# Gated cross-attention followed by a two-choice mixture of experts with shared expert

A Trainium2 kernel in raw Bass, and a series of changes to it. Each change is traced through the code, then its result is given.

The kernel runs cross-attention and then a mixture of experts in phases, and each phase is a block in which every engine has its own program ordered only by semaphores. In `mix`, 16 steps of 512 tokens pass through five `row` buffers: the sync engine loads x1, the scalar engine normalises, the tensor engine scores, ranks and runs the shared expert, and the vector engine chooses two experts and fills tail columns 1 to 3, column 0 being the GpSimd engine's. The GpSimd engine then scatters each finished row of 516 values into `c.rows1` at its slot and raises `scattered[G % NX]` by 64 per step. `blank_tails` fills the 128 rows beside each expert's last token with `c.blank`, and `passes` waits for `blanked1` before it loads tiles of 128 rows from `c.rows1`. A first round of expert passes sends rows on to `c.rows0`, and a second round sends the results to `out`.

## The inputs

The reference program's inputs, by name, type and shape:

~~~text
x: float32 [32, 256, 256]
ctx_768: float32 [32, 77, 192]
g_xattn: float32 [1]
g_ffn: float32 [1]
L0_xattn_Wq: float32 [256, 512]
L0_xattn_Wk: float32 [192, 512]
L0_xattn_Wv: float32 [192, 512]
L0_xattn_Wout: float32 [512, 256]
L0_xattn_bout: float32 [256]
L0_ffn_Wg: float32 [16, 256]
L0_ffn_W1: float32 [16, 256, 256]
L0_ffn_W2: float32 [16, 128, 256]
L0_ffn_Ws1: float32 [256, 512]
L0_ffn_Ws2: float32 [256, 256]
~~~

## The kernel

This version passes the check below. Parts that the changes do not touch are left out, as marked.

~~~python
from contextlib import ExitStack
from itertools import islice
import concourse.bass as bass
from concourse import mybir
ALU = mybir.AluOpType
ACT = mybir.ActivationFunctionType
AX = mybir.AxisListType
F32 = mybir.dt.float32
F32R = mybir.dt.float32r
BF16 = mybir.dt.bfloat16
I32 = mybir.dt.int32
P = 128
B, N, D = 32, 256, 256
CK, CD = 77, 192
H, DH = 8, 64
INNER = H * DH
E, HID = 16, 128
HS = 2 * HID
T = B * N
TILES = T // P
DC = D // P
GB = 4
GROUPS = B // GB
GK = GB * CK
HK = H * CK
HALF = HK // 2
CHOICES = 2
SLOT_TILES = TILES + E
PAIRS = SLOT_TILES // 2
ROW = 2 * D + 4
WHALF = DC * D + D
WROW = 2 * WHALF
FAR = 1 << 20
REGION = T + 2 * P
SLOT_ROWS = E // 2 * REGION
ROWS = SLOT_ROWS + P
LN_EPS = 1e-5
SCALE = DH ** -0.5
MPAR = DC * GB * HK
KP = 96
def wait(eng, sem, value):
    if not isinstance(value, int) or value > 0:
        eng.wait_ge(sem, value)
def f32(ap):
    return ap.bitcast(F32)
def products(nc, out, pairs, start=True, stop=True):
    last = None
    for n, (lh, ll, rh, rl) in enumerate(pairs):
        nc.tensor.matmul(out, lh, rh, start=start and n == 0, stop=False)
        nc.tensor.matmul(out, lh, rl, start=False, stop=False)
        last = nc.tensor.matmul(out, ll, rh, start=False, stop=stop and n == len(pairs) - 1)
    return last
# ... lines 53 to 57 left out
def allocator(nc, ctx):
    def sb(name, shape, dt=F32):
        return ctx.enter_context(nc.sbuf_tensor(name, shape, dt))
    def ps(name, shape):
        return ctx.enter_context(nc.psum_tensor(name, shape, F32))
    def sem(name):
        return ctx.enter_context(nc.semaphore(name))
    return sb, ps, sem
def rstd_steps(nc, v, stats, mean, rstd, var, chain, root_ready, root_done):
    step = [0]
    def link(ins):
        step[0] += 1
        ins.then_inc(chain, 1)
        v.wait_ge(chain, step[0])
# ... lines 72 to 111 left out
def load_group(sp, c, a, g):
    sp.dma_start(a.ctx_raw[:, 0, :], c.ctxT[0:P, bass.ds(g * GK, GK)]).then_inc(a.ctx_in, 16)
    for first in (0, CD - P):
        sp.dma_start(a.ctx_raw[first:first + CD - P, 1, :], c.ctxT[P:CD, bass.ds(g * GK, GK)]).then_inc(a.ctx_in, 16)
def load_x_side(sp, c, a, b, par):
    sp.dma_start(a.xT_raw[par][:, :, :],
                 c.xT[:, bass.ds(b * N, N)].rearrange("(c p) n -> p c n", p=P)).then_inc(a.xT_in[par], 16)
    sp.dma_start(a.ctxb_raw[par][:, 0, :], c.ctxT[0:P, bass.ds(b * CK, CK)]).then_inc(a.ctxb_in[par], 16)
    for first in (0, CD - P):
        sp.dma_start(a.ctxb_raw[par][first:first + CD - P, 1, :], c.ctxT[P:CD, bass.ds(b * CK, CK)]
                     ).then_inc(a.ctxb_in[par], 16)
def load_x(sp, c, a, b, par):
    sp.dma_start(a.x_tok[par][:, :, :], c.x[bass.ds(b * N, N), :].rearrange("(i p) d -> p i d", p=P)
                 ).then_inc(a.x_in[par], 16)
def high(nc, out, source, done):
    nc.scalar.activation(out, source, ACT.Copy).then_inc(done, 1)
def low(nc, lo, hi, source, done):
    nc.vector.tensor_tensor(lo, source, f32(hi), ALU.subtract).then_inc(done, 1)
def high_group(nc, act, a, g):
    act.wait_ge(a.ctx_in, 48 * (g + 1))
# ... lines 132 to 187 left out
def prepare(nc, c, a):
    XB = 3
    with ExitStack() as ctx:
# ... lines 191 to 211 left out
        with nc.Block() as block:
            @block.sync
            def _(sp):
                sp.dma_start(wk_raw[:, 0, :], c.Wk[0:P, :]).then_inc(wk_in, 16)
                for first in (0, CD - P):
                    sp.dma_start(wk_raw[first:first + CD - P, 1, :], c.Wk[P:CD, :]).then_inc(wk_in, 16)
                load_group(sp, c, a, 0)
                sp.dma_start(wq_raw[:, :, :], c.WqT.rearrange("(q p) d -> p q d", p=P)).then_inc(wq_in, 16)
                sp.dma_start(gates[:, 0:1], c.g_xattn.broadcast_to((P, 1))).then_inc(gates_in, 16)
                sp.dma_start(gates[:, 1:2], c.g_ffn.broadcast_to((P, 1))).then_inc(gates_in, 16)
                sp.dma_start(c.bias[:, :], c.bout.broadcast_to((P, D))).then_inc(gates_in, 16)
                for n in range(TILES // 4):
                    if n >= XB:
                        sp.wait_ge(stats_done, 4 * (n - XB + 1))
                    sp.dma_start(xs[n % XB][:, :, :], c.x[n * 512:(n + 1) * 512, :].rearrange("(i p) d -> p i d", p=P)
                                 ).then_inc(x_in[n % XB], 16)
                    if n == 1:
                        sp.dma_start(wv_raw[:, 0, :], c.Wv[0:P, :]).then_inc(wvo_in, 16)
                        for first in (0, CD - P):
                            sp.dma_start(wv_raw[first:first + CD - P, 1, :], c.Wv[P:CD, :]).then_inc(wvo_in, 16)
                        sp.dma_start(wo_raw[:, :, :], c.Wout.rearrange("(q p) n -> p q n", p=P)).then_inc(wvo_in, 16)
                    if n == XB:
                        sp.wait_ge(a.ctx_split, 1)
                        load_group(sp, c, a, 1)
                        load_x_side(sp, c, a, 0, 0)
                        load_x_side(sp, c, a, 1, 1)
                        load_x(sp, c, a, 0, 0)
            @block.gpsimd
            def _(pool):
                for w in (c.wq_hi, c.wq_lo):
                    nc.gpsimd.memset(f32(w[:, :, :]), 0.0).then_inc(zeroed, 1)
                pool.wait_ge(wk_hi_done, 1)
                nc.gpsimd.tensor_tensor(c.wk_lo[:, :, :], wk_raw[:, :, :], f32(c.wk_hi[:, :, :]),
                                        ALU.subtract).then_inc(wk_lo_done, 1)
                split_group(nc, pool, a, 0)
                nc.gpsimd.memset(c.ident[:, :], 0.0).then_inc(ident_done, 1)
                pool.wait_ge(ident_done, 1)
                nc.gpsimd.affine_select(out=c.ident[:, :], in_=c.ident[:, :], compare_op=ALU.not_equal, fill=1.0,
                                        base=0, pattern=[[-1, P]], channel_multiplier=1).then_inc(ident_done, 1)
                for w in (*a.PT, *a.V):
                    nc.gpsimd.memset(f32(w[:]), 0.0).then_inc(zeroed, 1)
                nc.gpsimd.memset(c.blank[:, 0:2 * D], 0.0).then_inc(c.blank_made, 1)
                nc.gpsimd.memset(c.blank[:, 2 * D:2 * D + 2].bitcast(I32), FAR).then_inc(c.blank_made, 1)
                nc.gpsimd.memset(c.blank[:, 2 * D + 2:], 0.0).then_inc(c.blank_made, 1)
                pool.wait_ge(w_hi, 1)
                nc.gpsimd.tensor_tensor(c.wv_lo[:, :, :], wv_raw[:, :, :], f32(c.wv_hi[:, :, :]), ALU.subtract)
                pool.wait_ge(w_hi, 2)
                nc.gpsimd.tensor_tensor(c.wo_lo[:, :, :], wo_raw[:, :, :], f32(c.wo_hi[:, :, :]),
                                        ALU.subtract)
                split_group(nc, pool, a, 1)
                split_batch(nc, pool, a, 0, 0)
            @block.tensor
            def _(pe):
                pe.wait_ge(wk_lo_done, 1)
                pe.wait_ge(a.ctx_split, 1)
                for n in range(4):
                    make_K(nc, pe, c, a, n, n)
                    pe.wait_ge(wq_lo_done, 2)
                    for k in range(4):
                        make_M(nc, pe, c, a, n, n, k)
                pe.wait_ge(a.ctx_split, 2)
                make_K(nc, pe, c, a, 4, 0)
            @block.scalar
            def _(act):
                act.wait_ge(wk_in, 48)
                high(nc, c.wk_hi[:, :, :], wk_raw[:, :, :], wk_hi_done)
                high_group(nc, act, a, 0)
                act.wait_ge(zeroed, 2)
                act.wait_ge(centred, 4)
                for j in range(2):
                    high(nc, head_rows(c.wq_hi, j), wq_raw[j * DH:(j + 1) * DH, :, :], wq_hi_done)
                act.wait_ge(gates_in, 48)
                nc.scalar.activation(c.tanh_g[:, :], gates[:, :], ACT.Tanh).then_inc(tanh_done, 1)
                for n in range(4):
                    high_K(nc, act, a, n)
                    for k in range(4):
                        high_M(nc, act, a, n, 0, n, k)
                    if n == 0:
                        act.wait_ge(wvo_in, 64)
                        high(nc, c.wv_hi[:, :, :], wv_raw[:, :, :], w_hi)
                    if n == 1:
                        act.wait_ge(wo_scaled, 1)
                        high(nc, c.wo_hi[:, :, :], wo_raw[:, :, :], w_hi)
                high_group(nc, act, a, 1)
                high_batch(nc, act, a, 0, 0)
                high_K(nc, act, a, 4)
                act.wait_ge(root_ready, 1)
                nc.scalar.activation(c.rstd1[:, :], c.rstd1[:, :], ACT.Sqrt).then_inc(root_done, 1)
# ... lines 300 to 335 left out
def attend(nc, c, a):
    with ExitStack() as ctx:
# ... lines 338 to 343 left out
        OT = [sb(f"OT_{s}", [P, 4, N], F32R) for s in ("hi", "lo")]
# ... lines 345 to 368 left out
        with nc.Block() as block:
            @block.sync
            def _(sp):
                def store(b, par):
                    sp.wait_ge(x1_done, 2 * b + 2)
                    sp.dma_start(c.x1[bass.ds(b * N, N), :].rearrange("(i p) d -> p i d", p=P),
                                 x1_tok[par][:, :, :]).then_inc(x1_out[par], 16)
                def blank_rows(dram):
                    sp.dma_start(dram[SLOT_ROWS:ROWS, :], c.blank[:, :]).then_inc(c.blanked, 16)
                def body(g, first, last):
                    for q in range(GB):
# ... lines 380 to 401 left out
            def _(pool):
                def norm(b, i):
                    pool.wait_ge(inv_done, 2 * b + i + 1)
                    pr = prob[i][:, :].rearrange("p (h k) -> p h k", h=H)
                    nc.gpsimd.tensor_tensor(pr, pr, row_sum[i][:, :].unsqueeze(2).broadcast_to((P, H, CK)),
                                            ALU.mult).then_inc(normed, 1)
                def body(g, first, last):
                    for q in range(GB):
                        b, par, nxt = GB * g + q, q % 2, (q + 1) % 2
                        if not (last and q == GB - 1):
                            split_batch(nc, pool, a, b + 1, nxt)
                        norm(b, 0)
                        if q == GB - 1 and exists(g + 2):
                            split_group(nc, pool, a, g + 2)
                        pool.wait_ge(a.x_in[par], 16 * (2 * g + q // 2 + 1))
                        xr = x_tok[par][:, :, :]
                        nc.gpsimd.tensor_tensor(xr, xr, c.bias[:, :].unsqueeze(1).broadcast_to((P, 2, D)),
                                                ALU.add).then_inc(biased, 1)
                        norm(b, 1)
                groups(pool, body)
            @block.tensor
            def _(pe):
# ... lines 424 to 470 left out
                def body(g, first, last):
                    for q in range(GB):
# ... lines 473 to 477 left out
                        if not last:
                            wait(pe, V_lo, 0 if first and q == 0 else b)
                            make_M_units(b, q, 0)
                        if not (first and q == 0):
# ... lines 482 to 509 left out
            def _(act):
                def exponentials(b, i):
                    act.wait_ge(sub_done, 2 * b + i + 1)
                    nc.scalar.activation(prob[i][:, :], prob[i][:, :], ACT.Exp,
                                         scale=c.rstd1[:, bass.ds(2 * b + i, 1)]).then_inc(exp_done, 1)
                def high_OT(b):
                    for k in range(2):
# ... lines 517 to 551 left out
            def _(v):
                S = ps_s[:, :, 0:HALF].rearrange("p a (h k) -> p a h k", h=4)
# ... lines 554 to 616 left out
def mix(nc, c):
    STEPS = TILES // 4
    NX = 5
    NW = 2
    K2 = CHOICES * E
    with ExitStack() as ctx:
# ... lines 623 to 681 left out
        def tail_of(G):
            return row[G % NX][:, :, 2 * D:]
        with nc.Block() as block:
            @block.sync
            def _(sp):
                def load_weights(e):
                    wait(sp, w_lo, e - NW + 1)
                    at, raw = raw_in[e % NW], w_raw[e % NW]
                    sp.dma_start(raw[:, 0:DC * D].rearrange("p (k h) -> p k h", k=DC),
                                 c.W1[e].rearrange("(k p) h -> p k h", p=P)).then_inc(at, 16)
                    sp.dma_start(raw[:, DC * D:WHALF], c.W2[e]).then_inc(at, 16)
                def load_rows(G):
                    u = G % NX
                    wait(sp, scattered[u], 64 * (G // NX))
                    sp.dma_start(row[u][:, :, 0:D], c.x1[G * 512:(G + 1) * 512, :].rearrange("(i p) d -> p i d", p=P)
                                 ).then_inc(x1_in[u], 16)
# ... lines 698 to 702 left out
                load_rows(2)
                load_weights(0)
                load_weights(1)
                load_rows(3)
                sp.wait_ge(ws_lo, 2)
                load_rows(4)
                for G in range(STEPS):
                    if NX <= G + 3 < STEPS:
                        load_rows(G + 3)
                    if G + NW < STEPS:
                        load_weights(G + NW)
                sp.wait_ge(tails_ready, 1)
                blank_tails(nc, sp, nc.sync, c, c.rows1, 1, range(E // 2), c.blanked1)
            @block.gpsimd
            def _(pool):
                g = nc.gpsimd
                exact = dict(allow_small_or_imprecise_dtypes=True)
                steps = [0]
                def link(ins):
                    steps[0] += 1
                    ins.then_inc(consts, 1)
                    pool.wait_ge(consts, steps[0])
                link(g.memset(ones[:, :], 1.0))
                link(g.memset(after[:, :], 1.0))
                link(g.affine_select(out=after[:, :], in_=after[:, :], compare_op=ALU.is_gt, fill=0.0, base=0,
# ... lines 728 to 736 left out
                link(g.iota(tokens[:, :], [[P, TILES]], base=0, channel_multiplier=1))
                pool.wait_ge(ws_hi, 1)
                g.tensor_tensor(ws1[1][:, :, :], ws1_raw, f32(ws1[0][:, :, :]), ALU.subtract).then_inc(ws_lo, 1)
                pool.wait_ge(ws_hi, 2)
                g.tensor_tensor(ws2[1][:, :, :], ws2_raw, f32(ws2[0][:, :, :]), ALU.subtract).then_inc(ws_lo, 1)
                link(g.iota(tile_start[:, :], [[0, 1]], base=0, channel_multiplier=P, **exact))
                link(g.memset(zeros[:, :], 0.0))
                def note(G):
                    wait(pool, scattered[G % NX], 64 * (G // NX))
                    g.tensor_copy(tail_of(G)[:, :, 0].bitcast(I32), tokens[:, 4 * G:4 * G + 4]).then_inc(noted, 1)
                def low_weights(e):
                    pool.wait_ge(w_hi, e + 1)
                    pool.wait_ge(masked, e + 1)
                    g.tensor_tensor(c.w_split[:, e, 1, :], w_raw[e % NW][:, :], f32(c.w_split[:, e, 0, :]),
                                    ALU.subtract).then_inc(w_lo, 1)
                def scatter(G):
                    pool.wait_ge(noted, G + 1)
                    for i in range(4):
                        if i % 2 == 0:
                            pool.wait_ge(added, 2 * G + i // 2 + 1)
                        t = 4 * G + i
                        pool.indirect_dma_start(c.rows1, bass.IndirectOffsetOnAxis(slot1[:, t:t + 1], 0),
                                                row[G % NX][:, i, :], None).then_inc(scattered[G % NX], 16)
                for G in range(STEPS + 1):
                    if G < STEPS:
                        note(G)
                        low_weights(G)
                    if G >= 1:
                        scatter(G - 1)
                for u in range(NX):
                    pool.wait_ge(scattered[u], 64 * len(range(u, STEPS, NX)))
            @block.tensor
            def _(pe):
                def transpose_y(G):
                    pe.wait_ge(y_ready, G + 1)
                    wait(pe, yT_lo, 2 * G)
                    for k in range(DC):
                        for i in range(4):
                            last = nc.tensor.transpose(ps_y[k][:, i * P:(i + 1) * P],
                                                       row[G % NX][:, i, D + k * P:D + (k + 1) * P], c.ident[:, :])
                        last.then_inc(yT_done, 1)
                def score(G):
                    pe.wait_ge(yT_lo, 2 * G + 2)
                    wait(pe, counted, G)
                    hi, lo = yT[G % 2]
                    for i in range(4):
                        token, out = slice(i * P, (i + 1) * P), ps_l[:, i, :]
                        for k in range(DC):
                            nc.tensor.matmul(out, hi[:, k, token], wg[:, k, :], start=k == 0, stop=False)
                            last = nc.tensor.matmul(out[:, 0:E], lo[:, k, token], wg[:, k, 0:E], start=False,
                                                    stop=k == DC - 1)
                    last.then_inc(l_done, 1)
                def hidden(G):
                    r = G % 2
                    for n in range(2):
                        for half_, first, done in ((0, HS + n * P, g_done), (1, n * P, u_done)):
                            j = 4 * G + 2 * n + half_
                            if j >= 3:
                                taken = silu_done if (j - 3) % 2 == 0 else a_done
                                pe.wait_ge(taken, (j - 3) // 2 + 1)
                            products(nc, ps_h[j % 3][:, :], [
                                (ws1[0][:, k, first:first + P], ws1[1][:, k, first:first + P],
                                 yT[r][0][:, k, :], yT[r][1][:, k, :]) for k in range(DC)]).then_inc(done, 1)
                def rank(G):
                    pe.wait_ge(masked, G + 1)
                    m = signed[G % 2][:, :, :, :].rearrange("p t k e -> p (t k e)")
                    nc.tensor.matmul(ps_before, after[:, :], m, start=True, stop=False)
                    for d in range(1, 4):
                        nc.tensor.matmul(ps_before[:, d * K2:], ones[:, :], m[:, 0:(4 - d) * K2],
                                         start=False, stop=d == 3)
                    for t in range(4):
                        last = nc.tensor.matmul(ps_count, ones[:, :], m[:, t * K2:(t + 1) * K2],
                                                start=t == 0, stop=t == 3)
                    last.then_inc(ranked, 1)
                def down(G):
                    p = G % 2
                    pe.wait_ge(aT_lo, 2 * G + 2)
                    for b in range(2):
                        wait(pe, added, 2 * (G - 1) + b + 1)
                        for i in (2 * b, 2 * b + 1):
                            last = products(nc, ps_o[b][:, i % 2, :], [
                                (aT[p][0][:, n, i * P:(i + 1) * P], aT[p][1][:, n, i * P:(i + 1) * P],
                                 ws2[0][:, n, :], ws2[1][:, n, :]) for n in range(2)])
                        last.then_inc(o_done, 1)
                transpose_y(0)
                pe.wait_ge(wg_ready, 1)
                score(0)
                pe.wait_ge(ws_lo, 2)
                pe.wait_ge(consts, 9)
                for G in range(STEPS + 1):
                    if G + 1 < STEPS:
                        transpose_y(G + 1)
                    if G >= 1:
                        down(G - 1)
                    if G < STEPS:
                        rank(G)
                        hidden(G)
                    if G + 1 < STEPS:
                        score(G + 1)
                pe.wait_ge(table_ready, 1)
                for n, column in enumerate((1, 0, 3, 2)):
                    last = nc.tensor.matmul(ps_table[:, n * SLOT_TILES:(n + 1) * SLOT_TILES],
                                            table[0:SLOT_TILES, column:column + 1], c.ident[0:SLOT_TILES, 0:SLOT_TILES],
                                            start=True, stop=True)
                last.then_inc(table_rows, 1)
            @block.scalar
            def _(act):
                def high_yT(G):
                    wait(act, u_done, 2 * (G - 1))
                    wait(act, l_done, G - 1)
                    for k in range(DC):
                        act.wait_ge(yT_done, 2 * G + k + 1)
                        nc.scalar.activation(yT[G % 2][0][:, k, :], ps_y[k][:, :], ACT.Copy).then_inc(yT_hi, 1)
                def silu(G, n):
                    j = 4 * G + 2 * n
                    act.wait_ge(g_done, 2 * G + n + 1)
                    wait(act, aT_lo, 2 * G + n - 1)
                    nc.scalar.activation(a[n][:, :], ps_h[j % 3][:, :], ACT.Silu).then_inc(silu_done, 1)
                def high_aT(G, n):
                    act.wait_ge(a_done, 2 * G + n + 1)
                    wait(act, o_done, 2 * (G - 1))
                    nc.scalar.activation(aT[G % 2][0][:, n, :], a[n][:, :], ACT.Copy).then_inc(aT_hi, 1)
# ... lines 859 to 864 left out
                def normalise(G):
                    act.wait_ge(x1_in[G % NX], 16 * (G // NX + 1))
                    for i in range(4):
                        t = 4 * G + i
# ... lines 869 to 877 left out
                act.wait_ge(ws_in, 32)
                nc.scalar.activation(ws1[0][:, :, :], ws1_raw, ACT.Copy).then_inc(ws_hi, 1)
                high_yT(0)
                nc.scalar.activation(ws2_raw, ws2_raw, ACT.Identity, scale=c.tanh_g[:, 1:2]).then_inc(ws_scaled, 1)
                act.wait_ge(ws_scaled, 1)
                nc.scalar.activation(ws2[0][:, :, :], ws2_raw, ACT.Copy).then_inc(ws_hi, 1)
                normalise(1)
                for G in range(STEPS):
                    if G + 1 < STEPS:
                        high_yT(G + 1)
                    high_weights(G)
                    halves(G)
                    silu(G, 0)
                    if G + 2 < STEPS:
                        normalise(G + 2)
                    high_aT(G, 0)
                    silu(G, 1)
                    high_aT(G, 1)
                act.wait_ge(tails_ready, 1)
                blank_tails(nc, act, nc.scalar, c, c.rows1, 1, range(E // 2, E), c.blanked1)
            @block.vector
            def _(v):
                V = nc.vector
                steps = [0]
                def link(ins):
                    steps[0] += 1
                    ins.then_inc(chain, 1)
                    v.wait_ge(chain, steps[0])
                def low_yT(G):
                    for k in range(DC):
                        v.wait_ge(yT_hi, 2 * G + k + 1)
                        V.tensor_tensor(yT[G % 2][1][:, k, :], ps_y[k][:, :], f32(yT[G % 2][0][:, k, :]),
                                        ALU.subtract).then_inc(yT_lo, 1)
                def choose(G):
                    v.wait_ge(l_done, G + 1)
                    at = ps_l
                    link(V.tensor_copy(logits[:, :, :], at[:, :, 0:E]))
                    link(V.tensor_tensor(logits[:, :, :], at[:, :, E:], logits[:, :, :], ALU.add))
                    source = logits
                    for k in range(CHOICES):
                        link(V.tensor_reduce(top[k][:, :], source[:, :, :], AX.X, ALU.max))
                        link(V.tensor_tensor(by_tile(equal), source[:, :, :], per_tile(top[k], E), ALU.is_equal))
                        link(V.tensor_tensor_scan(order[:, :], keep[:, :], equal[:, :], 0.0, ALU.mult, ALU.add))
                        chosen = V.scalar_tensor_tensor(mask[G % 2][:, :, k, :], by_tile(order), 1.0, by_tile(equal),
                                                        ALU.is_equal, ALU.mult)
                        if k == 0:
                            link(chosen)
                            link(V.scalar_tensor_tensor(rest[:, :, :], mask[G % 2][:, :, 0, :], -3e38, logits[:, :, :],
                                                        ALU.mult, ALU.add))
                            source = rest
                        else:
                            link(chosen)
                    V.tensor_tensor(signed[G % 2][:, :, :, :].rearrange("p t k e -> p t (k e)"),
                                    mask[G % 2][:, :, :, :].rearrange("p t k e -> p t (k e)"),
                                    sign[:, :].unsqueeze(1).broadcast_to((P, 4, K2)), ALU.mult).then_inc(masked, 1)
                def gaps(G):
                    V.tensor_tensor(gap[:, :, 0:E], logits[:, :, :], per_tile(top[0], E), ALU.subtract
                                    ).then_inc(gap_ready, 1)
                    V.tensor_tensor(gap[:, :, E], top[1][:, :], top[0][:, :], ALU.subtract).then_inc(gap_ready, 1)
                def weigh(G):
                    v.wait_ge(tanh_done, G + 1)
                    link(V.tensor_scalar(over[:, :, :], half[:, :, :], -1.0, 1.0, ALU.mult, ALU.add))
                    link(V.reciprocal(over[:, :, :], over[:, :, :]))
                    link(V.scalar_tensor_tensor(over[:, :, :], half[:, :, :], 1.0, over[:, :, :], ALU.add, ALU.mult))
                    link(V.tensor_reduce(total[:, :], over[:, :, 0:E], AX.X, ALU.add))
                    link(V.reciprocal(total[:, :], total[:, :]))
                    wait(v, scattered[G % NX], 64 * (G // NX))
                    tail = tail_of(G)
                    link(V.tensor_scalar(tail[:, :, 2], total[:, :], c.tanh_g[:, 1:2], None, ALU.mult))
                    V.tensor_tensor(tail[:, :, 3], over[:, :, E], tail[:, :, 2], ALU.mult)
                def place(G):
                    v.wait_ge(ranked, G + 1)
                    before = ps_before.rearrange("p (t x) -> p t x", t=4)
                    link(V.tensor_tensor(spot[:, :, :], before, reached[:, :].unsqueeze(1).broadcast_to((P, 4, K2)),
                                         ALU.add))
                    V.tensor_tensor(reached[:, :], ps_count, reached[:, :], ALU.add).then_inc(counted, 1)
                    v.wait_ge(counted, G + 1)
                    link(V.tensor_tensor(spot[:, :, :], spot[:, :, :],
                                         mask[G % 2][:, :, :, :].rearrange("p t k e -> p t (k e)"), ALU.mult))
                    with nc.allow_low_precision(reason="one whole number, the other terms are zero"):
                        V.tensor_reduce(tail_of(G)[:, :, 1].bitcast(I32), spot[:, :, 0:E], AX.X, ALU.add
                                        ).then_inc(placed, 1)
                        V.tensor_reduce(slot1[:, 4 * G:4 * G + 4], spot[:, :, E:], AX.X, ALU.add
                                        ).then_inc(placed, 1)
                def low_aT(G, n):
                    v.wait_ge(aT_hi, 2 * G + n + 1)
                    V.tensor_tensor(aT[G % 2][1][:, n, :], a[n][:, :], f32(aT[G % 2][0][:, n, :]),
                                    ALU.subtract).then_inc(aT_lo, 1)
                def multiply(G, n):
                    j = 4 * G + 2 * n + 1
                    v.wait_ge(silu_done, 2 * G + n + 1)
                    v.wait_ge(u_done, 2 * G + n + 1)
                    V.tensor_tensor(a[n][:, :], ps_h[j % 3][:, :], a[n][:, :], ALU.mult).then_inc(a_done, 1)
                def add_x1(G):
                    for b in range(2):
                        v.wait_ge(o_done, 2 * G + b + 1)
                        base = row[G % NX][:, 2 * b:2 * b + 2, 0:D]
                        V.tensor_tensor(base, ps_o[b][:, :, :], base, ALU.add).then_inc(added, 1)
                def tails():
                    link(V.tensor_scalar(back[:, :], sign[:, :], (P - 1) / 2, -(P - 1) / 2, ALU.mult, ALU.add))
                    V.tensor_tensor(c.tails[:, :], reached[0:1, :], back[0:1, :], ALU.add).then_inc(tails_ready, 1)
                def tables():
                    link(V.tensor_tensor(padded[:, :], reached[:, :], start[:, :], ALU.subtract))
# ... lines 981 to 999 left out
                    link(V.tensor_tensor(at_row[:, :], at_row[:, :], current[:, :], ALU.mult))
                    link(V.tensor_reduce(table[:, CHOICES:], by_choice(at_row), AX.X, ALU.add))
                    V.scalar_tensor_tensor(table[:, CHOICES:], by_choice(passed)[:, :, E - 1], float(SLOT_ROWS),
                                           table[:, CHOICES:], ALU.mult, ALU.add).then_inc(table_ready, 1)
                    link(V.memset(c.weights_at[:, :], 0))
                rstd_steps(nc, v, stats, mean2[:, :], rstd2[:, :], var2[:, :], chain2, root_ready, root_done)
                V.scalar_tensor_tensor(shift2[:, :], mean2[:, :], -1.0, rstd2[:, :], ALU.mult, ALU.mult
                                       ).then_inc(ln_ready, 1)
                v.wait_ge(wg_hi, 1)
                V.tensor_tensor(wg[:, :, E:], wg_raw[:, :, :], f32(wg[:, :, 0:E]), ALU.subtract).then_inc(wg_ready, 1)
                v.wait_ge(consts, 9)
                low_yT(0)
                for G in range(STEPS):
                    choose(G)
                    gaps(G)
                    if G >= 1:
                        add_x1(G - 1)
                    if G + 1 < STEPS:
                        low_yT(G + 1)
                    multiply(G, 0)
                    weigh(G)
                    place(G)
                    if G == STEPS - 1:
                        tails()
                    multiply(G, 1)
                    low_aT(G, 0)
                    low_aT(G, 1)
                v.wait_ge(consts, 11)
                tables()
                add_x1(STEPS - 1)
                v.wait_ge(table_rows, 1)
                V.tensor_copy(c.weights_at[:, 2:2 + CHOICES * SLOT_TILES], ps_table[:, 0:CHOICES * SLOT_TILES])
                V.tensor_copy(c.rows_at[:, :], ps_table[:, CHOICES * SLOT_TILES:])
def blank_tails(nc, eng, queue, c, dram, choice, experts, done):
    for first in experts[::4]:
        with ExitStack() as registers:
            held = [registers.enter_context(eng.register(f"tail_{choice}_{first + i}")) for i in range(4)]
            eng.load(held, c.tails[0:1, choice * E + first:choice * E + first + 4])
            for register in held:
                at = eng.snap(register, donate=True, min_val=0, max_val=SLOT_ROWS - P)
                queue.dma_start(dram[bass.ds(at, P), :], c.blank[:, :]).then_inc(done, 16)
def passes(nc, c):
    U = 10
    ROUNDS = PAIRS // U
    YROW, META_AT = D, 2 * D
    with ExitStack() as ctx:
        sb, ps, sem = allocator(nc, ctx)
        row = [sb(f"prow{i}", [P, 2, ROW]) for i in range(U)]
        yT = [[sb(f"eyT{i}_{s}", [P, DC, 2 * P], F32R) for s in ("hi", "lo")] for i in range(2)]
        silu = [sb(f"silu{i}", [P, 2, HID]) for i in range(2)]
        a = [sb(f"a{i}", [P, 2, HID]) for i in range(2)]
        aT = [[sb(f"aT{i}_{s}", [P, 2, P], F32R) for s in ("hi", "lo")] for i in range(2)]
        ps_y = [ps(f"ps_ey{i}", [P, DC, 2 * P]) for i in range(2)]
        ps_h = [ps(f"ps_h{i}", [P, 2, 2 * HID]) for i in range(2)]
        ps_a = [ps(f"ps_a{i}", [P, 2 * DC, P]) for i in range(2)]
        ps_z = [ps(f"ps_z{i}", [P, 2, D]) for i in range(2)]
        row_in = [sem(f"prow_in{i}") for i in range(U)]
# ... lines 1057 to 1073 left out
        with nc.Block() as block:
            @block.sync
            def _(sp):
                def load(dram, q):
                    u = q % U
                    wait(sp, scattered[u], 32 * (q // U))
                    with ExitStack() as registers:
                        held = [registers.enter_context(sp.register(f"rows_{q}_{i}")) for i in range(2)]
                        first = 2 * q
                        sp.load(held, c.rows_at[0:1, first:first + 2])
                        for i in range(2):
                            at = sp.snap(held[i], donate=True, min_val=0, max_val=ROWS - P)
                            sp.dma_start(row[u][:, i, :], dram[bass.ds(at, P), :]).then_inc(row_in[u], 16)
                sp.wait_ge(c.blanked1, 16 * E)
                for q in range(PAIRS):
                    load(c.rows1, q)
                    if q == U:
                        blank_tails(nc, sp, nc.sync, c, c.rows0, 0, range(E), c.blanked0)
                for u in range(U):
                    sp.wait_ge(scattered[u], 32 * ROUNDS)
                sp.wait_ge(c.blanked0, 16 * E)
                for q in range(PAIRS, 2 * PAIRS):
                    load(c.rows0, q)
            @block.gpsimd
            def _(pool):
                def send(q, u, dram, columns, index, bound):
                    pool.wait_ge(final, q + 1)
                    pool.sem_inc(go, 1)
                    for i in range(2):
                        target = row[u][:, i, META_AT + index:META_AT + index + 1].bitcast(I32)
                        pool.indirect_dma_start(
                            dram, bass.IndirectOffsetOnAxis(target, 0), row[u][:, i, 0:columns], None,
                            bounds_check=bound, oob_is_err=False).then_inc(scattered[u], 16)
                with pool.Fori(0, ROUNDS) as j:
                    for u in range(U):
                        send(U * j + u, u, c.rows0, ROW, 1, SLOT_ROWS - 1)
                with pool.Fori(ROUNDS, 2 * ROUNDS) as j:
                    for u in range(U):
                        send(U * j + u, u, c.out, D, 0, T - 1)
                for u in range(U):
                    pool.wait_ge(scattered[u], 64 * ROUNDS)
            @block.tensor
            def _(pe):
                def transpose_rows(q, u, j):
# ... lines 1118 to 1123 left out
                    last.then_inc(yT_done, 1)
                def split(at, first):
                    return (c.w_flat[:, bass.ds(at + first, D)], c.w_flat[:, bass.ds(at + (WHALF + first), D)])
                def hidden(q, p, at):
                    pe.wait_ge(yT_lo, q + 1)
                    wait(pe, a_done, 2 * (q - 1))
                    for i in range(2):
                        token = slice(i * P, (i + 1) * P)
                        last = products(nc, ps_h[p][:, i, :], [
                            (yT[p][0][:, k, token], yT[p][1][:, k, token], *split(at[i], k * D)) for k in range(DC)])
                    last.then_inc(h_done, 1)
                def transpose_a(q, p):
                    pe.wait_ge(a_done, 2 * q + 2)
                    wait(pe, aT_lo, q - 1)
                    for i in range(2):
                        last = nc.tensor.transpose(ps_a[p][:, i, :], a[p][:, i, :], c.ident[:, :])
                    last.then_inc(aT_done, 1)
                def down(q, p, at):
                    pe.wait_ge(aT_lo, q + 1)
                    wait(pe, final, q - 1)
                    for i in range(2):
                        last = products(nc, ps_z[p][:, i, :], [
                            (aT[p][0][:, i, :], aT[p][1][:, i, :], *split(at[i], DC * D))])
                    last.then_inc(z_done, 1)
# ... lines 1148 to 1171 left out
            def _(act):
                for first in (0, ROUNDS):
                    exists = inside(first)
                    def step(s, u, j):
                        if exists(s):
                            p = u % 2
                            act.wait_ge(yT_done, s + 1)
                            wait(act, h_done, s - 1)
                            nc.scalar.activation(yT[p][0][:, :, :], ps_y[p][:, :, :], ACT.Copy).then_inc(yT_hi, 1)
                        if exists(s - 1):
                            q, p = s - 1, (u - 1) % 2
                            act.wait_ge(h_done, q + 1)
                            wait(act, a_done, 2 * (q - 1))
                            nc.scalar.activation(silu[p][:, :, :], ps_h[p][:, :, HID:], ACT.Silu).then_inc(silu_done, 1)
                        if exists(s - 2):
                            q, p = s - 2, u % 2
                            act.wait_ge(aT_done, q + 1)
                            wait(act, z_done, q - 1)
                            nc.scalar.activation(aT[p][0][:, :, :], ps_a[p][:, 0:2, :], ACT.Copy).then_inc(aT_hi, 1)
                    rounds(act, step, first, lag=2)
            @block.vector
            def _(v):
                V = nc.vector
                for first, choice in ((0, 1), (ROUNDS, 0)):
                    exists = inside(first)
                    weight = META_AT + 2 + choice
                    def step(s, u, j):
# ... lines 1199 to 1203 left out
                        if exists(s - 1):
                            q, p, b = s - 1, (u - 1) % 2, (u - 1) % U
                            v.wait_ge(silu_done, q + 1)
                            wait(v, aT_done, q - 1)
                            for i in range(2):
                                V.scalar_tensor_tensor(a[p][:, i, :], ps_h[p][:, i, 0:HID],
                                                       row[b][:, i, weight:weight + 1], silu[p][:, i, :],
                                                       ALU.mult, ALU.mult).then_inc(a_done, 1)
                        if exists(s - 2):
                            q, p = s - 2, u % 2
                            v.wait_ge(aT_hi, q + 1)
                            V.tensor_tensor(aT[p][1][:, :, :], ps_a[p][:, 0:2, :], f32(aT[p][0][:, :, :]),
                                            ALU.subtract).then_inc(aT_lo, 1)
                        if exists(s - 3):
                            q, p, b = s - 3, (u - 3) % 2, (u - 3) % U
# ... lines 1219 to 1222 left out
def flamingo(nc, x, xT, ctxT, g_xattn, g_ffn, WqT, Wk, Wv, Wout, bout, WgT, W1, W2, Ws1, Ws2, out, upto=9):
# ... lines 1224 to 1227 left out
    c.x1 = nc.dram_tensor("x1_scratch", (T, D), F32, kind="Internal").ap()
    c.rows1 = nc.dram_tensor("rows1_scratch", (ROWS, ROW), F32, kind="Internal").ap()
    c.rows0 = nc.dram_tensor("rows0_scratch", (ROWS, ROW), F32, kind="Internal").ap()
# ... lines 1231 to 1260 left out
_INS = ["x", "xT", "ctxT", "g_xattn", "g_ffn", "WqT", "Wk", "Wv", "Wout", "bout", "WgT", "W1", "W2", "Ws1", "Ws2"]
def kernel(**inputs):
# ... lines 1263 to 1287 left out
    for name in _INS:
        arrays[f"in_{name}"] = a = np.ascontiguousarray(laid[name])
        args.append(nc.dram_tensor(f"in_{name}", a.shape, mybir.dt.from_np(a.dtype), kind="ExternalInput").ap())
    out = nc.dram_tensor("out", (T, D), F32, kind="ExternalOutput").ap()
# ... lines 1292 to 1295 left out
~~~

## The check

Each version is built for the chip and then run in the instruction-level simulator with its race detector on. The run must end, and the outputs must be finite and agree with the reference within bounds. A version can fail by a data race (a PSUM bank conflict among them), a semaphore race, a deadlock, NaN or inf, wrong values, a read of memory that it has not written, or a refusal by the build. The simulator fills memory that was never written with NaN and refuses most reads of bytes that still belong to an earlier tile.

## Change 1, to the kernel above

~~~diff
--- before.py
+++ after.py
@@ -712,7 +712,7 @@
                     if G + NW < STEPS:
                         load_weights(G + NW)
                 sp.wait_ge(tails_ready, 1)
-                blank_tails(nc, sp, nc.sync, c, c.rows1, 1, range(E // 2), c.blanked1)
+                blank_tails(nc, sp, nc.sync, c, c.rows1, 1, range(E), c.blanked1)
             @block.gpsimd
             def _(pool):
                 g = nc.gpsimd
@@ -746,7 +746,7 @@
                     g.tensor_copy(tail_of(G)[:, :, 0].bitcast(I32), tokens[:, 4 * G:4 * G + 4]).then_inc(noted, 1)
                 def low_weights(e):
                     pool.wait_ge(w_hi, e + 1)
-                    pool.wait_ge(masked, e + 1)
+                    wait(pool, aT_lo, 2 * e)
                     g.tensor_tensor(c.w_split[:, e, 1, :], w_raw[e % NW][:, :], f32(c.w_split[:, e, 0, :]),
                                     ALU.subtract).then_inc(w_lo, 1)
                 def scatter(G):
@@ -893,8 +893,6 @@
                     high_aT(G, 0)
                     silu(G, 1)
                     high_aT(G, 1)
-                act.wait_ge(tails_ready, 1)
-                blank_tails(nc, act, nc.scalar, c, c.rows1, 1, range(E // 2, E), c.blanked1)
             @block.vector
             def _(v):
                 V = nc.vector
@@ -941,11 +939,11 @@
                     link(V.scalar_tensor_tensor(over[:, :, :], half[:, :, :], 1.0, over[:, :, :], ALU.add, ALU.mult))
                     link(V.tensor_reduce(total[:, :], over[:, :, 0:E], AX.X, ALU.add))
                     link(V.reciprocal(total[:, :], total[:, :]))
-                    wait(v, scattered[G % NX], 64 * (G // NX))
                     tail = tail_of(G)
                     link(V.tensor_scalar(tail[:, :, 2], total[:, :], c.tanh_g[:, 1:2], None, ALU.mult))
                     V.tensor_tensor(tail[:, :, 3], over[:, :, E], tail[:, :, 2], ALU.mult)
                 def place(G):
+                    wait(v, scattered[G % NX], 64 * (G // NX))
                     v.wait_ge(ranked, G + 1)
                     before = ps_before.rearrange("p (t x) -> p t x", t=4)
                     link(V.tensor_tensor(spot[:, :, :], before, reached[:, :].unsqueeze(1).broadcast_to((P, 4, K2)),
~~~

The sync engine now blanks all E tails of rows1, `low_weights` waits on `aT_lo` instead of `masked`, and the vector engine's wait on `scattered` moves from `weigh` to `place`. Two things are to be checked: whether `weigh(G)` writes `tail_of(G)` only after the last scatter out of `row[G % NX]` has finished, and whether the `aT_lo` wait in `low_weights` closes no cycle of waits.

`scatter(G)` raises `scattered[G % NX]` by 4 × 16 = 64, and `load_rows(G)` opens with `wait(sp, scattered[u], 64 * (G // NX))`. For G = 7 that is 64 on slot 2, the whole of `scatter(2)`. Only then does the load bring `x1_in[2]` to 32. The scalar engine's `normalise(7)` waits for 32 in its step 5, ahead of `high_yT(7)` in step 6, which raises `yT_hi` to 16. The vector engine's `low_yT(7)` waits for 16 in step 6, and `weigh(7)` writes the tail in step 7. So the write follows the scatter, though the wait in `place` comes after it. Below G = 5 the target is 0.

`low_aT` raises `aT_lo` to 2e at the end of vector step e-1, and `low_weights(e)` needs 2e. That step's `place` needs `scatter(e-6)`. `normalise(e+1)`, in scalar step e-1, needs `load_rows(e+1)`, hence `scatter(e-4)`; `load_weights(e-1)` ahead of it needs `w_lo` at e-2. The GpSimd engine has all of these ahead of `low_weights(e)`, so no circle closes. The sync engine's 16 tails give 16 × 16 = 256 on `blanked1`, as `passes` asks.

Verdict: it passes the check.

Result: the version passed the check.

## Change 2, to the kernel above

~~~diff
--- before.py
+++ after.py
@@ -746,7 +746,7 @@
                     g.tensor_copy(tail_of(G)[:, :, 0].bitcast(I32), tokens[:, 4 * G:4 * G + 4]).then_inc(noted, 1)
                 def low_weights(e):
                     pool.wait_ge(w_hi, e + 1)
-                    pool.wait_ge(masked, e + 1)
+                    wait(pool, aT_lo, 2 * e)
                     g.tensor_tensor(c.w_split[:, e, 1, :], w_raw[e % NW][:, :], f32(c.w_split[:, e, 0, :]),
                                     ALU.subtract).then_inc(w_lo, 1)
                 def scatter(G):
@@ -786,17 +786,16 @@
                             last = nc.tensor.matmul(out[:, 0:E], lo[:, k, token], wg[:, k, 0:E], start=False,
                                                     stop=k == DC - 1)
                     last.then_inc(l_done, 1)
-                def hidden(G):
+                def hidden(G, n):
                     r = G % 2
-                    for n in range(2):
-                        for half_, first, done in ((0, HS + n * P, g_done), (1, n * P, u_done)):
-                            j = 4 * G + 2 * n + half_
-                            if j >= 3:
-                                taken = silu_done if (j - 3) % 2 == 0 else a_done
-                                pe.wait_ge(taken, (j - 3) // 2 + 1)
-                            products(nc, ps_h[j % 3][:, :], [
-                                (ws1[0][:, k, first:first + P], ws1[1][:, k, first:first + P],
-                                 yT[r][0][:, k, :], yT[r][1][:, k, :]) for k in range(DC)]).then_inc(done, 1)
+                    for half_, first, done in ((0, HS + n * P, g_done), (1, n * P, u_done)):
+                        j = 4 * G + 2 * n + half_
+                        if j >= 3:
+                            taken = silu_done if (j - 3) % 2 == 0 else a_done
+                            pe.wait_ge(taken, (j - 3) // 2 + 1)
+                        products(nc, ps_h[j % 3][:, :], [
+                            (ws1[0][:, k, first:first + P], ws1[1][:, k, first:first + P],
+                             yT[r][0][:, k, :], yT[r][1][:, k, :]) for k in range(DC)]).then_inc(done, 1)
                 def rank(G):
                     pe.wait_ge(masked, G + 1)
                     m = signed[G % 2][:, :, :, :].rearrange("p t k e -> p (t k e)")
@@ -823,16 +822,17 @@
                 score(0)
                 pe.wait_ge(ws_lo, 2)
                 pe.wait_ge(consts, 9)
-                for G in range(STEPS + 1):
+                for G in range(STEPS):
                     if G + 1 < STEPS:
                         transpose_y(G + 1)
+                    hidden(G, 0)
+                    rank(G)
                     if G >= 1:
                         down(G - 1)
-                    if G < STEPS:
-                        rank(G)
-                        hidden(G)
                     if G + 1 < STEPS:
                         score(G + 1)
+                    hidden(G, 1)
+                down(STEPS - 1)
                 pe.wait_ge(table_ready, 1)
                 for n, column in enumerate((1, 0, 3, 2)):
                     last = nc.tensor.matmul(ps_table[:, n * SLOT_TILES:(n + 1) * SLOT_TILES],
@@ -941,11 +941,11 @@
                     link(V.scalar_tensor_tensor(over[:, :, :], half[:, :, :], 1.0, over[:, :, :], ALU.add, ALU.mult))
                     link(V.tensor_reduce(total[:, :], over[:, :, 0:E], AX.X, ALU.add))
                     link(V.reciprocal(total[:, :], total[:, :]))
-                    wait(v, scattered[G % NX], 64 * (G // NX))
                     tail = tail_of(G)
                     link(V.tensor_scalar(tail[:, :, 2], total[:, :], c.tanh_g[:, 1:2], None, ALU.mult))
                     V.tensor_tensor(tail[:, :, 3], over[:, :, E], tail[:, :, 2], ALU.mult)
                 def place(G):
+                    wait(v, scattered[G % NX], 64 * (G // NX))
                     v.wait_ge(ranked, G + 1)
                     before = ps_before.rearrange("p (t x) -> p t x", t=4)
                     link(V.tensor_tensor(spot[:, :, :], before, reached[:, :].unsqueeze(1).broadcast_to((P, 4, K2)),
@@ -1009,21 +1009,28 @@
                 V.tensor_tensor(wg[:, :, E:], wg_raw[:, :, :], f32(wg[:, :, 0:E]), ALU.subtract).then_inc(wg_ready, 1)
                 v.wait_ge(consts, 9)
                 low_yT(0)
+                choose(0)
+                gaps(0)
                 for G in range(STEPS):
-                    choose(G)
-                    gaps(G)
+                    if G >= 1:
+                        multiply(G - 1, 1)
+                        low_aT(G - 1, 0)
+                        low_aT(G - 1, 1)
+                    if G + 1 < STEPS:
+                        low_yT(G + 1)
+                    multiply(G, 0)
+                    place(G)
+                    if G == STEPS - 1:
+                        tails()
+                    weigh(G)
                     if G >= 1:
                         add_x1(G - 1)
                     if G + 1 < STEPS:
-                        low_yT(G + 1)
-                    multiply(G, 0)
-                    weigh(G)
-                    place(G)
-                    if G == STEPS - 1:
-                        tails()
-                    multiply(G, 1)
-                    low_aT(G, 0)
-                    low_aT(G, 1)
+                        choose(G + 1)
+                        gaps(G + 1)
+                multiply(STEPS - 1, 1)
+                low_aT(STEPS - 1, 0)
+                low_aT(STEPS - 1, 1)
                 v.wait_ge(consts, 11)
                 tables()
                 add_x1(STEPS - 1)
@@ -1037,7 +1044,7 @@
             eng.load(held, c.tails[0:1, choice * E + first:choice * E + first + 4])
             for register in held:
                 at = eng.snap(register, donate=True, min_val=0, max_val=SLOT_ROWS - P)
-                queue.dma_start(dram[bass.ds(at, P), :], c.blank[:, :]).then_inc(done, 16)
+                queue.dma_start(dram[bass.ds(at, P), D:], c.blank[:, D:]).then_inc(done, 16)
 def passes(nc, c):
     U = 10
     ROUNDS = PAIRS // U
~~~

The step loops of the tensor and vector engines are reordered with `hidden` split in two, two waits are replaced or moved, and `blank_tails` writes only columns from D on. Two things are to be checked: whether columns 0:D of every tail row that `passes` loads have been written, and whether the new order leaves no cycle among `a_done`, `silu_done`, `counted`, `added` and `aT_lo`.

`queue.dma_start(dram[bass.ds(at, P), D:], c.blank[:, D:])` writes columns 256 to 515 of each tail row. `c.rows1` is an `Internal` tensor, NaN until written. `scatter` writes whole rows of 516, but only at the tokens' slots. `load(c.rows1, q)` in `passes` reads `dram[bass.ds(at, P), :]`, 128 whole rows. Where an expert's count is no multiple of 128, its last tile holds rows that only `blank_tails` filled, and 256 of their 516 values were never written. The wait for `blanked1` at 256 is met and orders the writes, yet writes nothing into columns 0:D. The load therefore brings NaN out of `c.rows1`. By `bounds_check=bound, oob_is_err=False` those rows would later be dropped, since `FAR` is 1 << 20, above both `SLOT_ROWS - 1` and `T - 1`; the simulator refuses the values.

The waits close no cycle. The head of vector step G gives `a_done` and `aT_lo` 2G. `down(G - 1)` needs that `aT_lo` and `added` at 2G-2 from step G-1. `score(G + 1)` needs `counted` at G+1 from `place(G)`, whose `rank(G)` comes earlier. `hidden(G, 1)` needs `a_done` 2G and `silu_done` 2G+1. The run thus reaches `passes` and fails there.

Verdict: it produces NaN or inf.

Result: the version produced NaN or inf.

~~~text
NonfiniteError: rows1_scratch has 31488 nan elements, 47.674418604651166%
~~~

## Change 3, to the kernel above

~~~diff
--- before.py
+++ after.py
@@ -941,7 +941,6 @@
                     link(V.scalar_tensor_tensor(over[:, :, :], half[:, :, :], 1.0, over[:, :, :], ALU.add, ALU.mult))
                     link(V.tensor_reduce(total[:, :], over[:, :, 0:E], AX.X, ALU.add))
                     link(V.reciprocal(total[:, :], total[:, :]))
-                    wait(v, scattered[G % NX], 64 * (G // NX))
                     tail = tail_of(G)
                     link(V.tensor_scalar(tail[:, :, 2], total[:, :], c.tanh_g[:, 1:2], None, ALU.mult))
                     V.tensor_tensor(tail[:, :, 3], over[:, :, E], tail[:, :, 2], ALU.mult)
~~~

The vector engine's wait on `scattered[G % NX]` in `weigh` is removed, and nothing else is edited. Two things are to be checked: whether the writes of `weigh` and `place` to `tail_of(G)` still follow the earlier scatter that read `row[G % NX]`, and whether the wait in `load_rows(G)` is ordered before `choose(G)` through `x1_in`, `y_ready` and `l_done`.

`weigh(G)` writes columns 2 and 3 of `tail_of(G)` and `place(G)` column 1, while the earlier reader of that buffer is `scatter(G - 5)`. Its four DMAs raise `scattered[G % NX]` by 64, so after k scatters from a slot the count is 64k. `load_rows(G)` still holds `wait(sp, scattered[u], 64 * (G // NX))`. For G = 12 the slot is 2 and the target 128, which means `scatter(2)` and `scatter(7)` have landed. The vector engine's writes need to follow that wait.

The DMA behind the wait brings `x1_in[2]` to 48, and `normalise(12)` asks for 16 × 3 = 48 in scalar step 10. `transpose_y(12)` waits for `y_ready` at 13. The scalar engine's `high_yT(12)` follows `normalise(12)` in its program, in step 11, and raises `yT_hi` to 26. The vector engine's `low_yT(12)` waits for 26 and raises `yT_lo` to 26, on which `score(12)` waits before it raises `l_done` to 13. `choose(12)` waits for 13 and stands ahead of `weigh(12)` and `place(12)` on the same engine. Both writes thus follow the scatter by this chain; for G below 5 no earlier scatter exists.

Verdict: it passes the check.

Result: the version passed the check.

## Change 4, to the kernel above

~~~diff
--- before.py
+++ after.py
@@ -712,7 +712,7 @@
                     if G + NW < STEPS:
                         load_weights(G + NW)
                 sp.wait_ge(tails_ready, 1)
-                blank_tails(nc, sp, nc.sync, c, c.rows1, 1, range(E // 2), c.blanked1)
+                blank_tails(nc, sp, nc.sync, c, c.rows1, 1, range(E), c.blanked1)
             @block.gpsimd
             def _(pool):
                 g = nc.gpsimd
~~~

The sync engine's `blank_tails` call for `c.rows1` covers `range(E)` instead of `range(E // 2)`, and nothing else is edited. Two things are to be checked: whether no tail of `c.rows1` is written by two queues without an order between them, and whether `blanked1` at `16 * E` in `passes` means that every blanking DMA has landed.

`blank_tails(nc, sp, nc.sync, c, c.rows1, 1, range(E), c.blanked1)` now issues 16 DMAs, for experts 0 to 15. The scalar engine still calls `blank_tails` with `range(E // 2, E)`, experts 8 to 15. Both load their start rows from the same entries of `c.tails`, columns 24 to 31, so each of these eight tails of 128 rows is written twice, once from each queue. Directly before them each engine waits only for `tails_ready` at 1, and inside `blank_tails` no wait stands between DMAs. The Trainium skill, "DMA: Bandwidth & Descriptors", states that placing two DMAs even on the same queue or engine does not order them and that only a waited completion semaphore does. The two writes to `c.rows1` are therefore unordered, a data race. Both carry `c.blank`, so the bytes would be alike on a chip in either order.

`blanked1` now receives (16 + 8) × 16 = 384 increments, while `passes` waits for `16 * E` = 256. Any 256 of the 384 satisfy it, so a tail can still be partly unwritten when `load(c.rows1, q)` reads it. That second fault lies in `passes`, after `mix` has issued the colliding writes, so the race between the writes is met first.

Verdict: it fails with a data race.

Result: the version failed with a data race.

~~~text
RaceCondition: Single-core race (core 0)
WRITE(rows1_scratch) without proper synchronization with prior op WRITE(rows1_scratch) that updates blanked1 to 48, but this WRITE only waited on blanked1 >= 0. Both are SDMA packets (numbered per (queue, engine) ring, over the whole run, in the order their producers registered them): prior is packets on HWDGE queue of Activation (qActDynamicHW) engines 0,1,2,3,4,5,6,7,8,9,10,11,12,13,14,15 (#0 on engine 0); current is packets on HWDGE queue of SP (qSPDynamicHW) engines 0,1,2,3,4,5,6,7,8,9,10,11,12,13,14,15 (#304 on engine 0): different DMA queues, and nothing but a waited semaphore orders pac [cut]
[cut]
~~~
